# A change to a kernel

A Trainium2 kernel in raw Bass. Each change is traced through the code before it is run; then its result is given, and at the end why.

## The inputs

From the reference program:

~~~python
kernel_name = 'mk_adj_preln_d4_adj_r2_9d6167'
~~~

The reference program's inputs, by name, type and shape:

~~~text
x: float32 [4096, 128]
adj: float32 [4096, 4096]
L0_gnn_t: float32 [1]
L0_gnn_alpha: float32 [1]
L0_gnn_W: float32 [128, 128]
L0_gnn_b: float32 [128]
L1_gnn_ff0_w: float32 [2, 128, 128]
L1_gnn_ff1_w: float32 [2, 128, 128]
L1_gnn_attn_w: float32 [2, 256]
L1_gnn_g1: float32 [128]
L1_gnn_b1: float32 [128]
L1_gnn_g2: float32 [128]
L1_gnn_b2: float32 [128]
L2_gnn_cmt_weight: float32 [4096]
L2_gnn_W: float32 [128, 128]
L2_gnn_a: float32 [256]
~~~

## The kernel

This version passes the check below. Parts that the changes do not touch are left out, as marked.

~~~python
from contextlib import ExitStack
import concourse.bass as bass
from concourse import mybir
P = 128
ALU = mybir.AluOpType
ACT = mybir.ActivationFunctionType
F32 = mybir.dt.float32
U8 = mybir.dt.uint8
AX_X = mybir.AxisListType.X
EPS = 1e-5
class Steps:
    def __init__(self, eng, sem):
        self.eng, self.sem, self.done, self.extra = eng, sem, 0, None
    def mark(self, ins):
        ins.then_inc(self.sem, 1)
        self.done += 1
    def wait(self):
        self.eng.wait_ge(self.sem, self.done if self.extra is None else self.extra + self.done)
    def then(self, ins):
        self.mark(ins)
        self.wait()
    def enter(self, turn, per_turn):
        self.start, self.per_turn, self.extra = self.done, per_turn, turn * per_turn
    def leave(self, turns):
        assert self.done - self.start == self.per_turn, (self.done - self.start, self.per_turn)
        self.done, self.extra = self.start + self.per_turn * turns, None
def graph_layers(nc, x, adj, adj_t, diag, alpha, w0_t, bias0, ff0, ff0_t, ff1_t, attn, g1, b1, g2, b2,
                 w2, w2_t, a2, out, kept0):
    N, D = x.shape
    T = N // P
    Q = 4
    S = T // Q
    QC = S * P
    DW = D + 1
    PW = D + 4
    HEADS = 2
    BANK = 512
    NB = (S + 2) // 3
    STREAM = 4
    DEEP = 8
    EB = 3
    WEIGHTS = 15
    with ExitStack() as ctx:
        def sb(name, shape, dt=F32):
            return ctx.enter_context(nc.sbuf_tensor(name, shape, dt))
        def sem(name):
            return ctx.enter_context(nc.semaphore(name))
        mask = sb("mask", [P, T * N], U8)
        X = sb("X", [P, T, D])
        G = sb("G", [P, 2, T, DW])
        ring = sb("ring", [P, 5, QC])
        U = sb("U", [P, S * DW])
        V = sb("V", [P, S, D])
# ... lines 54 to 70 left out
        R = ring[:, 0, :]
        E = [ring[:, 1 + i, :] for i in range(EB)]
# ... lines 73 to 95 left out
        acc = ctx.enter_context(nc.psum_tensor("acc", [P, NB, BANK], F32))
        turn = ctx.enter_context(nc.psum_tensor("turn", [P, 2 * BANK], F32))
        mix = ctx.enter_context(nc.psum_tensor("mix", [P, NB, BANK], F32))
# ... lines 99 to 101 left out
        SLOPE = {1: 0.01, 2: 0.01, 3: 0.2}
        rank = {1: score1[:, :, 0], 2: score1[:, :, 1], 3: score2[:, :, 0]}
        row = {1: score1[:, :, 2], 2: score1[:, :, 3], 3: score2[:, :, 1]}
        EARLY = T - S
        early_top = {1: 1, 3: 4}
        late_top = {1: 2, 2: 3, 3: 5}
# ... lines 108 to 118 left out
        f_turned, f_wide, f_projected, f_placed = sem("f_turned"), sem("f_wide"), sem("f_projected"), sem("f_placed")
        top_placed, top_spread, bias_made, row_shifted = sem("top_placed"), sem("top_spread"), sem("bias_made"), sem("row_shifted")
        rq_shifted, fix_made = sem("rq_shifted"), sem("fix_made")
        v_made, w_made, r_made, g_scaled = sem("v_made"), sem("w_made"), sem("r_made"), sem("g_scaled")
# ... lines 123 to 135 left out
        block = ctx.enter_context(nc.Block())
        def fixed(v):
            return isinstance(v, int)
        def span(t, start, n):
            return t[:, start:start + n] if fixed(start) else t[:, bass.ds(start, n)]
        def blocks(t, q, n=S, at=0):
            return span(t, q * S + at, n)
        def width(b):
            return min(3, S - 3 * b)
        def quarters(eng, first, last, body, steps=None, per_turn=0):
            with eng.Fori(first, last + 1) as q:
                if steps:
                    steps.enter(q - first if first else q, per_turn)
                body(q)
            if steps:
                steps.leave(last + 1 - first)
        def wait(eng, signal, count):
            if not fixed(count) or count > 0:
                eng.wait_ge(signal, count)
        @block.sync
        def _(sp):
            def load_x(q):
                sp.dma_start(X[:, q * S:(q + 1) * S, :],
                             x[q * QC:(q + 1) * QC, :].rearrange("(s p) d -> p s d", p=P)).then_inc(x_loaded[q], 16)
            def stream(src, slots, loaded, used, h, q, some=range(T)):
                L = len(loaded)
# ... lines 162 to 170 left out
            def layer0(q, some=range(T)):
                stream(adj_t, lambda s: ring[:, s, :], slot_loaded, slot_used, 0, q, some)
            def layer3(q):
                stream(adj, lambda s: stream3[:, s, :], deep_loaded, deep_used, 4, q)
# ... lines 175 to 195 left out
            def bring_back(q):
                sp.wait_ge(ff_done, q + Q + 1)
                sp.dma_start(flat, span(kept0, q * QC, QC)).then_inc(back, 16)
            quarters(sp, 0, Q - 1, bring_back)
            sp.wait_ge(e_made, 3 * Q * T)
            layer3(0)
            quarters(sp, 1, Q - 1, layer3)
            sp.wait_ge(stored, 16 * Q)
        @block.gpsimd
        def _(pool):
            nc.gpsimd.memset(ident[:, :], 0.0).then_inc(ident_zero, 1)
            pool.wait_ge(ident_zero, 1)
            nc.gpsimd.affine_select(out=ident[:, :], in_=ident[:, :], compare_op=ALU.not_equal, fill=1.0,
                                    base=0, pattern=[[-1, P]], channel_multiplier=1).then_inc(consts_made, 1)
        @block.tensor
        def _(pe):
            def products(n, k, lhs, g, done, fix):
                for s in range(S):
                    b = s // 3
                    if fix and k == EARLY and s % 3 == 0:
                        pe.wait_ge(acc_scaled, fix * NB - NB + b + 1)
                    if k == 0 and s % 3 == 0:
                        wait(pe, acc_taken, n * NB - NB + b + 1 if not (fixed(n) and n == 0) else 0)
                    mm = pe.matmul(acc[:, b, (s % 3) * DW:(s % 3) * DW + DW], lhs[:, s * P:(s + 1) * P], g,
                                   start=(k == 0 and s % 3 == 0), stop=(k == T - 1), skip_group_check=True)
                    if k == T - 1 and (s % 3 == 2 or s == S - 1):
                        mm.then_inc(acc_summed[b], 1)
                    elif s == S - 1:
                        mm.then_inc(done, 1)
                    elif fix and k == EARLY - 1 and s % 3 == 2:
                        mm.then_inc(acc_paused[b], 1)
            def spread(col, dst):
                return pe.transpose(dst, col.broadcast_to([P, P]), ident[:, :])
            def turn_v():
                for s in range(S):
                    mm = pe.transpose(turn[:, s * P:(s + 1) * P], V[:, s, :], ident[:, :])
                return mm
            def feed(p, weights, wide, spreads, posts):
                def turned():
                    pe.wait_ge(f_norm, p + 1)
                    wait(pe, rows_kept, spreads)
                    turn_v().then_inc(f_turned, 1)
                def project():
                    pe.wait_ge(f_wide, p + 1)
                    wait(pe, f_placed, p)
                    wait(pe, post_done, posts)
                    for s in range(S):
                        mm = pe.matmul(mix[:, s // 3, (s % 3) * PW:(s % 3) * PW + wide],
                                       U[:, s * P:(s + 1) * P], weights, start=True, stop=True,
                                       skip_group_check=True)
                    mm.then_inc(f_projected, 1)
                return turned, project
            def post1(j, spreads, feeds):
                def turned():
                    pe.wait_ge(n_norm, j + 1)
                    pe.wait_ge(rows_kept, spreads)
                    turn_v().then_inc(n_turned, 1)
                def apply(h):
                    pe.wait_ge(n_wide, j + 1)
                    pe.wait_ge(f_placed, feeds)
                    for s in range(S):
                        mm = pe.matmul(mixed[:, s * P:(s + 1) * P], U[:, s * P:(s + 1) * P], ff1T[:, h, :],
                                       start=True, stop=True, skip_group_check=True)
                    mm.then_inc(ff_done, 1)
                return turned, apply
            def spread_top(i):
                pe.wait_ge(top_placed, i)
                spread(top, one).then_inc(top_spread, 1)
            def spread_rows(m):
                pe.wait_ge(rq_ready, m + 1)
                wait(pe, rows_kept, m)
                for s in range(S):
                    mm = spread(rq[:, s:s + 1], turn[:, s * P:(s + 1) * P])
                mm.then_inc(rows_spread, 1)
            def run(h, q, hooks):
                n = q + h * Q
                for k in range(T):
                    if h == 0:
                        pe.wait_ge(slot_loaded[k % STREAM], (q * (T // STREAM) + k // STREAM + 1) * 16)
                        pe.wait_ge(mask_made, q * T + k + 1)
                        if fixed(q) and q == 0 and k % S == 0:
                            pe.wait_ge(f_placed, k // S + 1)
                        lhs, used = ring[:, k % STREAM, :], slot_used
                    elif h == 4:
                        pe.wait_ge(deep_loaded[k % DEEP], (q * (T // DEEP) + k // DEEP + 1) * 16)
                        if fixed(q) and q == 0 and k % S == 0:
                            pe.wait_ge(f_norm, 4 * Q + k // S + 1)
                        lhs, used = stream3[:, k % DEEP, :], deep_used
                    else:
                        pe.wait_ge(e_made, (n - Q) * T + k + 1)
                        if fixed(q) and q == 0 and k % S == 0:
                            pe.wait_ge(g_scaled, (h - 1) * Q + k // S + 1)
                        lhs, used = E[k % EB], e_used
                        if k == 0 and h != 2 and not (fixed(q) and q == 0):
                            pe.wait_ge(fixed_v, fixes[h])
                    products(n, k, lhs, G[:, h % 2, k, :], used, fixes[h] if h in fixes and fixed(q) and q == 0 else 0)
                    if k in hooks:
                        hooks[k]()
            pe.wait_ge(consts_made, 1)
            pe.wait_ge(w0_loaded, 16)
            own = [feed(p, w0T, D, 0, 0) for p in range(Q)]
            own[0][0]()
            own[0][1]()
            def scores_behind_projections():
                pe.wait_ge(weights_loaded, 16 * WEIGHTS)
                pe.wait_ge(f_placed, Q)
                for h, raw in enumerate(ff0raw + [w2raw]):
                    mm = pe.matmul(one[:, 2 * h:2 * h + 2], raw, attnc[:, 2 * h:2 * h + 2], start=True, stop=True,
                                   skip_group_check=True)
                mm.then_inc(qv_summed, 1)
            run(0, 0, {2: own[1][0], 4: own[1][1], 9: own[2][0], 12: own[2][1], 17: own[3][0], 20: own[3][1],
                       28: scores_behind_projections})
            def stage0(q, more={}):
                turned, project = feed(Q + q - 1, proj1, PW, 0, q)
                run(0, q, {19: turned, 22: project} | more)
            pe.wait_ge(qv_placed, 1)
            quarters(pe, 1, Q - 2, stage0)
            stage0(Q - 1, {25: lambda: spread_top(early_top[1]), 28: lambda: spread_rows(0)})
            def stage1(q):
                m = q + kept_rows[1]
                first = fixed(q) and q == 0
                turned, project = feed(q + 2 * Q, ff0T1, D, m, q + Q)
                if first:
                    own = feed(2 * Q - 1, proj1, PW, 1, Q)
                    hooks = {13: own[0], 15: own[1], 18: lambda: spread_top(late_top[1]), 21: lambda: spread_rows(1),
                             24: lambda: spread_top(late_top[2]), 27: turned, 30: project, 31: lambda: spread_rows(m)}
                else:
                    rows_turned, apply = post1(q - 1, m, q + 2 * Q)
                    hooks = {11: rows_turned, 13: lambda: apply(0), 22: turned, 26: project, 28: lambda: spread_rows(m)}
                run(1, q, hooks)
            stage1(0)
            quarters(pe, 1, Q - 1, stage1)
            def stage2(q):
                m = q + kept_rows[2]
                first = fixed(q) and q == 0
                rows_turned, apply = post1(q - 1 + Q, m, 3 * Q if first else q - 1 + 3 * Q)
                hooks = {11: rows_turned, 13: lambda: apply(0 if first else 1)}
                if not first:
                    turned, project = feed(q - 1 + 3 * Q, proj2, D + 2, m, q + 2 * Q)
                    hooks.update({25: turned, 28: project})
                if fixed(q) and q == Q - 1:
                    hooks[30] = lambda: spread_top(early_top[3])
                    hooks[31] = lambda: spread_rows(m)
                else:
                    hooks[30] = lambda: spread_rows(m)
                run(2, q, hooks)
            stage2(0)
            pe.wait_ge(qv2_placed, 1)
            quarters(pe, 1, Q - 2, stage2)
            stage2(Q - 1)
            def spread_mean():
                pe.wait_ge(mean_ready, 1)
                pe.wait_ge(f_placed, 4 * Q)
                pe.matmul(mixed[:, 0:D], hmean.broadcast_to([P, P]), proj2[:, 0:D], start=True, stop=True)\
                    .then_inc(mean_spread, 1)
            rows_turned, apply = post1(2 * Q - 1, kept_rows[3] - 1, 4 * Q - 1)
            turned, project = feed(4 * Q - 1, proj2, D + 2, kept_rows[3] - 1, 3 * Q)
            run(3, 0, {9: rows_turned, 11: lambda: apply(1), 18: turned, 20: project,
                       22: lambda: spread_top(late_top[3]), 23: lambda: spread_rows(kept_rows[3] - 1), 26: spread_mean,
                       28: lambda: spread_rows(kept_rows[3])})
            def stage3(q):
                run(3, q, {28: lambda: spread_rows(q + kept_rows[3])})
            quarters(pe, 1, Q - 2, stage3)
            run(3, Q - 1, {})
            run(4, 0, {})
            quarters(pe, 1, Q - 1, lambda q: run(4, q, {}))
        @block.scalar
        def _(act):
            def settle():
                act.copy(seen, ident[:, 0:1])
            def normalise(dst, src, mul, add, func, done):
                for s in range(S):
                    ins = act.activation(dst(s), src(s), func, bias=add(s), scale=mul(s))
                if done is not None:
                    ins.then_inc(done, 1)
            def local(t):
                return lambda s: t[:, s:s + 1]
            def of_v(s):
                return V[:, s, :]
            def deviation(got, n, done):
                act.wait_ge(got, n)
                act.activation(dev[:, :], var[:, :], ACT.Sqrt).then_inc(done, 1)
            def widen(got, n, done, scale_=None, bias_=None, halves=None):
                act.wait_ge(got, n)
                for c in range(2):
                    src, dst = turn[:, c * BANK:(c + 1) * BANK], U[:, c * BANK:(c + 1) * BANK]
                    if halves is not None:
                        ins = act.activation(dst, src, ACT.Identity, accum_out=hpart[c])
                    elif scale_ is not None:
                        ins = act.activation(dst, src, ACT.Identity, bias=bias_, scale=scale_)
                    else:
                        ins = act.copy(dst, src)
                ins.then_inc(done, 1)
            def feed(h, p, q, posts=0):
                def of_x(s):
                    return blocks(X, q, 1, s)[:, 0, :]
                if h == 2:
                    act.wait_ge(rows_kept, 1)
                    def known(i):
                        return lambda s: blocks(norms[:, i, :], q, 1, s)
                    wait(act, saved, 0 if fixed(q) and q == 0 else q * 16)
                    settle()
                    normalise(of_v, of_x, known(0), known(1), ACT.Relu, f2_in)
                    act.wait_ge(f2_in, q + Q + 1)
                    normalise(of_v, of_v, known(2), known(3), ACT.Identity, f_norm)
                else:
                    deviation(f_var, p - Q + 1 if h > 2 else p + 1, f_dev)
                    act.wait_ge(f_scale, p - Q + 1 if h > 2 else p + 1)
                    settle()
                    if h == 4:
                        normalise(lambda s: blocks(G[:, 0, :, :], q, 1, s)[:, 0, 0:D], of_x, local(scale), local(shift),
                                  ACT.Relu, f_norm)
                        return
                    normalise(of_v, of_x, local(scale), local(shift), ACT.Relu, f2_in if h == 1 else f_norm)
                    if h == 1:
                        deviation(f2_var, q + 1, f2_dev)
                        act.wait_ge(f2_scale, q + 1)
                        normalise(of_v, of_v, local(scale), local(shift), ACT.Identity, f_norm)
                if h in (1, 2):
                    widen(f_turned, p + 1, f_wide, g1c, b1c)
                elif h == 3:
                    wait(act, half_summed, 0 if fixed(q) and q == 0 else q * 1)
                    widen(f_turned, p + 1, f_wide, halves=True)
                else:
                    widen(f_turned, p + 1, f_wide)
                act.wait_ge(f_projected, p + 1)
                for b in range(NB):
                    c = width(b)
                    got = mix[:, b, 0:c * PW].rearrange("p (s d) -> p s d", d=PW)
                    ins = act.copy(blocks(G[:, h % 2, :, :], q, c, 3 * b)[:, :, 0:D], got[:, :, 0:D])
                    if h == 1:
                        ins = act.copy(blocks(score1, q, c, 3 * b), got[:, :, D:D + 4])
                    if h == 3:
                        ins = act.copy(blocks(score2, q, c, 3 * b), got[:, :, D:D + 2])
                ins.then_inc(f_placed, 1)
            def early_exponentials(h):
                s_ = SLOPE[h]
                act.wait_ge(bias_made, early_top[h])
                act.activation(G[:, h % 2, 0:EARLY, D], rank[h][:, 0:EARLY], ACT.Exp, bias=vbias, scale=s_).then_inc(v_made, 1)
                act.activation(rank[h][:, 0:EARLY], rank[h][:, 0:EARLY], ACT.Exp, bias=wbias, scale=1.0 - s_).then_inc(w_made, 1)
                act.wait_ge(rq_shifted, fixes[h])
                act.activation(rq[:, :], rq[:, :], ACT.Exp, scale=-(1.0 - s_)).then_inc(rq_ready, 1)
            def exponentials(h):
                s_ = SLOPE[h]
                lo = EARLY if h in fixes else 0
                act.wait_ge(bias_made, late_top[h])
                act.activation(G[:, h % 2, lo:T, D], rank[h][:, lo:T], ACT.Exp, bias=vbias, scale=s_).then_inc(v_made, 1)
                act.activation(rank[h][:, lo:T], rank[h][:, lo:T], ACT.Exp, bias=wbias, scale=1.0 - s_).then_inc(w_made, 1)
                act.wait_ge(row_shifted, h)
                act.activation(row[h], row[h], ACT.Exp, scale=-(1.0 - s_)).then_inc(r_made, 1)
            def late_rows(h):
                s_ = SLOPE[h]
                exponentials(h)
                act.wait_ge(fall_made, fixes[h])
                act.activation(fold, fold, ACT.Exp).then_inc(fold_made, 1)
                rows_columns(kept_rows[h] - 1, h, 0)
                act.activation(vfix, fall, ACT.Exp, scale=s_)
                act.activation(wfix, fall, ACT.Exp, scale=1.0 - s_).then_inc(fix_made, 1)
                act.wait_ge(rows_spread, kept_rows[h])
                act.wait_ge(e_made, (h - 1) * Q * T + EARLY)
                rows_out()
            def put_right(h):
                act.wait_ge(fix_made, fixes[h])
                act.activation(rank[h][:, 0:EARLY], rank[h][:, 0:EARLY], ACT.Copy, scale=wfix).then_inc(fixed_w, 1)
                act.wait_ge(e_used, (h - 1) * Q * (T - 1) + EARLY)
                for c in range(Q - 1):
                    g = G[:, h % 2, c * S:(c + 1) * S, :]
                    ins = act.activation(g, g, ACT.Copy, scale=vfix)
                ins.then_inc(fixed_v, 1)
            def rows_columns(m, h, q):
                if fixed(q) and q == 0:
                    act.wait_ge(r_made, h)
                wait(act, rows_spread, m)
                act.copy(rq[:, :], blocks(row[h], q)).then_inc(rq_ready, 1)
            def rows_out():
                act.copy(R[:, 0:BANK], turn[:, 0:BANK])
                act.copy(R[:, BANK:2 * BANK], turn[:, BANK:2 * BANK]).then_inc(rows_kept, 1)
            def rows_copy(h, q):
                act.wait_ge(rows_spread, q + kept_rows[h])
                act.wait_ge(e_made, (q + (h - 1) * Q) * T)
                rows_out()
            def next_rows(h, q):
                rows_columns(q + kept_rows[h] - 1, h, q)
                rows_copy(h, q)
            def divide(n, lonely=None):
                act.wait_ge(inv_ready, n + 1)
                settle()
                if lonely is not None:
                    normalise(of_v, lambda s: lonely, local(zero), lambda s: 0.0, ACT.Copy, None)
                normalise(lambda s: U3[:, s, 0:D], lambda s: U3[:, s, 0:D], local(inv), lambda s: 0.0, ACT.Copy, divided)
            def layer_input(q):
                settle()
                normalise(of_v, lambda s: blocks(X, q, 1, s)[:, 0, :],
                          lambda s: blocks(norms[:, 0, :], q, 1, s), lambda s: blocks(norms[:, 1, :], q, 1, s),
                          ACT.Relu, None)
            def take(n):
                wait(act, post_done, n)
                for b in range(NB):
                    w = width(b) * DW
                    act.wait_ge(acc_summed[b], n + 1)
                    act.copy(U[:, b * 3 * DW:b * 3 * DW + w], acc[:, b, 0:w]).then_inc(acc_taken, 1)
            def post1(h, q):
                j = q + h * Q
                take(j + Q)
                divide(j + Q)
                deviation(n_var, j + 1, n_dev)
                act.wait_ge(n_scale, j + 1)
                normalise(of_v, lambda s: U3[:, s, 0:D], local(scale), local(shift), ACT.Identity, n_norm)
                act.wait_ge(n_norm, j + 1)
                widen(n_turned, j + 1, n_wide, g2c, b2c)
                act.wait_ge(ff_done, j + 1)
                act.activation(V[:, :, :], mixed3, ACT.Exp)
                act.activation(mixed3, mixed3, ACT.Relu).then_inc(exp_made, 1)
                if h == 0:
                    act.wait_ge(post_done, j + Q + 1)
                    act.activation(V[:, :, :], V[:, :, :], ACT.Copy, bias=-1.0, scale=1.0 / HEADS).then_inc(half_made, 1)
                    act.wait_ge(half_made, q + 1)
                    act.dma_start(span(kept0, q * QC, QC), V[:, :, :].rearrange("p s d -> p (s d)")).then_inc(saved, 16)
            act.wait_ge(consts_made, 1)
            for q in range(Q):
                act.wait_ge(x_loaded[q], 16)
                feed(0, q, q)
            def post0(q):
                act.wait_ge(f_turned, q + Q)
                settle()
                act.activation(V[:, :, :], blocks(G[:, 0, :, :], q)[:, :, 0:D], ACT.Copy, scale=restc).then_inc(own_made, 1)
                take(q)
                divide(q)
            def stage0(q):
                post0(q - 1)
                act.wait_ge(post_done, q)
                feed(1, q - 1 + Q, q - 1)
            act.wait_ge(weights_loaded, 16 * WEIGHTS)
            act.wait_ge(qv_placed, 1)
            quarters(act, 1, Q - 1, stage0)
            early_exponentials(1)
            act.wait_ge(rows_spread, 1)
            act.wait_ge(slot_used, (Q - 1) * (T - 1) + T - STREAM + 1)
            rows_out()
            post0(Q - 1)
            act.wait_ge(post_done, Q)
            feed(1, 2 * Q - 1, Q - 1)
            late_rows(1)
            exponentials(2)
            feed(2, 2 * Q, 0)
            layer_input(0)
            put_right(1)
            next_rows(1, 1)
            def stage1(q):
                post1(0, q - 1)
                feed(2, q + 2 * Q, q)
                layer_input(q)
                next_rows(1, q + 1)
            quarters(act, 1, Q - 2, stage1)
            post1(0, Q - 2)
            feed(2, 3 * Q - 1, Q - 1)
            layer_input(Q - 1)
            next_rows(2, 0)
            post1(0, Q - 1)
            act.wait_ge(saved, 16 * Q)
            layer_input(0)
            next_rows(2, 1)
            def stage2(q, rows=True):
                post1(1, q - 1)
                act.wait_ge(post_done, q + 2 * Q)
                feed(3, q - 1 + 3 * Q, q - 1)
                if not (fixed(q) and q == Q):
                    layer_input(q)
                if rows:
                    next_rows(2, q + 1)
            quarters(act, 1, Q - 2, stage2)
            stage2(Q - 1, rows=False)
            early_exponentials(3)
            act.wait_ge(rows_spread, kept_rows[3] - 1)
            act.wait_ge(e_made, 2 * Q * T)
            rows_out()
            stage2(Q, rows=False)
            late_rows(3)
            put_right(3)
            next_rows(3, 1)
            def stage3(q, rows=True):
                n = q - 1 + 3 * Q
                take(n)
                divide(n, mean2)
                act.wait_ge(post_done, q + 3 * Q)
                feed(4, q - 1 + 4 * Q, q - 1)
                if rows:
                    next_rows(3, q + 1)
            act.wait_ge(mean_kept, 1)
            quarters(act, 1, Q - 2, stage3)
            stage3(Q - 1, rows=False)
            stage3(Q, rows=False)
            def store(q):
                take(q + 4 * Q)
                act.wait_ge(post_done, q + 4 * Q + 1)
                act.dma_start(span(out.rearrange("(t p) d -> p t d", p=P), q * S, S), V[:, :, :]).then_inc(stored, 16)
            quarters(act, 0, Q - 1, store)
        @block.vector
        def _(dve):
            st = Steps(dve, dve_step)
            STAGE0, STAGE1, STAGE2, STAGE3 = 20, 5, 12, 7
            V3 = V[:, :, :]
            Uf = U3[:, :, 0:D]
            Ud = U3[:, :, D]
            def wide(t):
                return t[:, :].unsqueeze(2).broadcast_to([P, S, D])
            def statistics(src, made):
                def half():
                    for s in range(S // 2):
                        dve.bn_stats(stats[:, s, :], src(s))
                def rest():
                    for s in range(S // 2, S):
                        ins = dve.bn_stats(stats[:, s, :], src(s))
                    st.then(ins)
                    dve.tensor_tensor(twice, stats[:, :, 1], stats[:, :, 4], ALU.add)
                    dve.tensor_tensor(apart, stats[:, :, 1], stats[:, :, 4], ALU.subtract)
                    st.then(dve.tensor_tensor(squares, stats[:, :, 2], stats[:, :, 5], ALU.add))
                    dve.tensor_scalar(mean[:, :], twice, 0.5, None, ALU.mult)
                    dve.tensor_tensor(apart, apart, apart, ALU.mult)
                    st.then(dve.tensor_scalar(squares, squares, 1.0 / D, EPS, ALU.mult, ALU.add))
                    dve.scalar_tensor_tensor(var[:, :], apart, 0.25, squares, ALU.mult, ALU.add).then_inc(made, 1)
                return [half, rest]
            def scales(got, n, done, keep=None):
                dve.wait_ge(got, n)
                st.then(dve.reciprocal(scale[:, :], dev[:, :]))
                if keep is not None:
                    i, q = keep
                    st.mark(dve.tensor_copy(blocks(norms[:, i, :], q), scale[:, :]))
                ins = dve.scalar_tensor_tensor(shift[:, :], mean[:, :], -1.0, scale[:, :], ALU.mult, ALU.mult)
                if keep is not None:
                    st.then(ins)
                    ins = dve.tensor_copy(blocks(norms[:, i + 1, :], q), shift[:, :])
                ins.then_inc(done, 1)
            def feed(h, p, q):
                c = p - Q + 1 if h > 2 else p + 1
                def first_scales():
                    wait(dve, f_norm, p)
                    scales(f_dev, c, f_scale, keep=(0, q) if h == 1 else None)
                def input_ready():
                    dve.wait_ge(f2_in, q + 1)
                def second_scales():
                    scales(f2_dev, q + 1, f2_scale, keep=(2, q))
                def halves():
                    dve.wait_ge(f_wide, p + 1)
                    wait(dve, half_summed, 0 if fixed(q) and q == 0 else q * 1)
                    dve.scalar_tensor_tensor(hmean, hpart[0], hpart[1], hmean, ALU.add, ALU.add).then_inc(half_summed, 1)
                steps = statistics(lambda s: blocks(X, q, 1, s)[:, 0, :], f_var) + [first_scales]
                if h == 1:
                    half, rest = statistics(of_v, f2_var)
                    steps += [lambda: (input_ready(), half()), rest, second_scales]
                if h == 3:
                    steps += [halves]
                return steps
            def of_v(s):
                return V[:, s, :]
            def early_of(h):
                def first():
                    dve.wait_ge(f_placed, (2 * Q if h == 1 else 4 * Q) - 1)
                    dve.reduce_max(top, rank[h][:, 0:EARLY], AX_X).then_inc(top_placed, 1)
                def second():
                    i = early_top[h]
                    dve.wait_ge(top_spread, i)
                    wait(dve, w_made, i - 1)
                    st.then(dve.reduce_max(first_top, one, AX_X))
                    biases(h, first_top)
                    wait(dve, rows_spread, kept_rows[h] - 2)
                    dve.tensor_scalar(rq[:, :], row[h][:, 0:S], first_top, 0.0, ALU.add, ALU.max).then_inc(rq_shifted, 1)
                return [first, second]
            def biases(h, largest):
                dve.tensor_scalar(vbias, largest, -SLOPE[h], None, ALU.mult)
                dve.tensor_scalar(wbias, largest, -(1.0 - SLOPE[h]), None, ALU.mult).then_inc(bias_made, 1)
            def top_of(h):
                late = h in fixes
                def first():
                    dve.wait_ge(f_placed, 2 * Q if h < 3 else 4 * Q)
                    dve.reduce_max(top, rank[h][:, EARLY if late else 0:T], AX_X).then_inc(top_placed, 1)
                def second():
                    i = late_top[h]
                    dve.wait_ge(top_spread, i)
                    dve.wait_ge(w_made, i - 1)
                    if late:
                        dve.wait_ge(fold_made, fixes[h] - 1) if fixes[h] > 1 else None
                    st.then(dve.reduce_max(bigc, one, AX_X))
                    if late:
                        st.then(dve.tensor_tensor(bigc, bigc, first_top, ALU.max))
                    biases(h, bigc)
                    if late:
                        a = row[h][:, 0:S]
                        dve.tensor_tensor(fall, first_top, bigc, ALU.subtract)
                        dve.tensor_scalar(fold, a, first_top, None, ALU.add)
                        st.then(dve.tensor_scalar(later, a, bigc, None, ALU.add))
                        dve.scalar_tensor_tensor(fold, fold, SLOPE[h], fold, ALU.mult, ALU.max)
                        st.then(dve.scalar_tensor_tensor(later, later, SLOPE[h], later, ALU.mult, ALU.max))
                        dve.tensor_tensor(fold, fold, later, ALU.subtract).then_inc(fall_made, 1)
                    dve.tensor_scalar(row[h], row[h], bigc, 0.0, ALU.add, ALU.max).then_inc(row_shifted, 1)
                return [first, second]
            def scale_sums(h):
                dve.wait_ge(fold_made, fixes[h])
                for b in range(NB):
                    if b < NB - 1:
                        dve.wait_ge(acc_paused[b], fixes[h])
                    else:
                        dve.wait_ge(e_used, (h - 1) * Q * (T - 1) + EARLY)
                    c = width(b)
                    sums = acc[:, b, 0:c * DW].rearrange("p (s d) -> p s d", d=DW)
                    f = fold[:, 3 * b:3 * b + c].unsqueeze(2).broadcast_to([P, c, DW])
                    dve.tensor_tensor(sums, sums, f, ALU.mult).then_inc(acc_scaled, 1)
            def scale_g(h, part):
                if part == 0:
                    dve.wait_ge(v_made, early_top[h] if h in fixes else late_top[h])
                elif part == Q - 1:
                    dve.wait_ge(v_made, late_top[h])
                gp = G[:, h % 2, part * S:(part + 1) * S, :]
                v = gp[:, :, D:D + 1].broadcast_to([P, S, D])
                dve.tensor_tensor(gp[:, :, 0:D], gp[:, :, 0:D], v, ALU.mult).then_inc(g_scaled, 1)
            def run(h, q, hooks):
                m = q + (h - 1) * Q
                early = fixed(q) and q == 0 and h in fixes
                dve.wait_ge(rows_kept, q + kept_rows[h] - (1 if early else 0))
                if early:
                    dve.wait_ge(w_made, early_top[h])
                elif fixed(q) and q == 0:
                    dve.wait_ge(w_made, late_top[h])
                elif h in fixes:
                    dve.wait_ge(fixed_w, fixes[h])
                for k in range(T):
                    if early and k == EARLY:
                        dve.wait_ge(rows_kept, kept_rows[h])
                        dve.wait_ge(w_made, late_top[h])
                    if k >= EB:
                        dve.wait_ge(e_used, m * (T - 1) + k - EB + 1)
                    elif fixed(q) and m == 0:
                        if k < EB - 1:
                            dve.wait_ge(slot_used, Q * (T - 1) - 1 + k)
                        else:
                            dve.wait_ge(acc_summed[NB - 1], Q)
                    elif k == 0:
                        wait(dve, e_used, m * (T - 1))
                    elif k == 1:
                        dve.wait_ge(acc_summed[NB - 1], m + Q)
                    dve.scalar_tensor_tensor(E[k % EB], R, rank[h][:, k:k + 1], span(mask, q * QC + k * N, QC),
                                             ALU.max, ALU.mult).then_inc(e_made, 1)
                    if k in hooks:
                        hooks[k]()
            def diagonal(q, s):
                return span(mask, q * (S * (N + P)) + s * (N + P), P)
            def at(ks, steps):
                assert len(ks) == len(steps)
                return dict(zip(ks, steps))
# ... lines 745 to 751 left out
            for q in range(1, Q):
                dve.wait_ge(x_loaded[q], 16)
            def masks(q, hooks):
                for k in range(T):
                    dve.wait_ge(slot_loaded[k % STREAM], (q * (T // STREAM) + k // STREAM + 1) * 16)
# ... lines 757 to 772 left out
            def post0(q):
                def divisors():
                    dve.wait_ge(acc_taken, (q + 1) * NB)
                    st.then(dve.tensor_scalar(inv[:, :], Ud, alphac, restc, ALU.mult, ALU.add))
                    st.then(dve.tensor_scalar(zero[:, :], inv[:, :], 0.0, None, ALU.is_equal))
                    st.then(dve.tensor_tensor(inv[:, :], inv[:, :], zero[:, :], ALU.add))
                    st.mark(dve.reciprocal(inv[:, :], inv[:, :]))
                    st.then(dve.tensor_scalar(zero[:, :], zero[:, :], -1.0, 1.0, ALU.mult, ALU.add))
                    st.then(dve.tensor_tensor(inv[:, :], inv[:, :], zero[:, :], ALU.mult))
                    dve.wait_ge(own_made, q + 1)
                    dve.scalar_tensor_tensor(Uf, Uf, alphac, V3, ALU.mult, ALU.add).then_inc(inv_ready, 1)
                def bias():
                    dve.wait_ge(divided, q + 1)
                    st.then(dve.tensor_tensor(Uf, Uf, bias0_b.unsqueeze(1).broadcast_to([P, S, D]), ALU.add))
                def add():
                    dve.scalar_tensor_tensor(blocks(X, q), Uf, 0.0, blocks(X, q), ALU.max, ALU.add)\
                        .then_inc(post_done, 1)
                    dve.wait_ge(post_done, q + 1)
                def self_loops():
                    dve.wait_ge(mask_made, (q + 1) * T)
                    for s in range(S):
                        ins = dve.tensor_tensor(diagonal(q, s), diagonal(q, s), ident[:, :], ALU.max)
                    st.mark(ins)
                return [divisors, bias, add, self_loops]
            def stage0(q, more={}):
                post, fed = post0(q - 1), feed(1, q - 1 + Q, q - 1)
                masks(q, at([1, 4, 5, 17, 6, 7, 9, 12, 13, 15], post + fed) | more)
            quarters(dve, 1, Q - 2, stage0, st, STAGE0)
            early = early_of(1)
            stage0(Q - 1, {27: early[0], 29: early[1], 30: lambda: scale_g(1, 0), 31: lambda: scale_g(1, 1)})
            def post1(h, q):
                j = q + h * Q
                n = j + Q
                def divisors():
                    dve.wait_ge(acc_taken, (n + 1) * NB)
                    dve.reciprocal(inv[:, :], Ud).then_inc(inv_ready, 1)
                def residual():
                    dve.wait_ge(divided, n + 1)
                    st.then(dve.tensor_tensor(Uf, Uf, V3, ALU.add))
                def scal():
                    if h == 0:
                        dve.wait_ge(f_norm, q + 2 * Q + 1)
                    else:
                        dve.wait_ge(f_norm, q + 3 * Q)
                    scales(n_dev, j + 1, n_scale)
                def elu():
                    dve.wait_ge(exp_made, j + 1)
                    ins = dve.scalar_tensor_tensor(V3, V3, 1.0, mixed3, ALU.min, ALU.add)
                    if h == 0:
                        ins.then_inc(post_done, 1)
                    else:
                        st.mark(ins)
                def both():
                    dve.wait_ge(back, 16 * (q + 1))
                    st.wait()
                    st.then(dve.scalar_tensor_tensor(V3, V3, 1.0 / HEADS, kept, ALU.mult, ALU.add))
                def add():
                    dve.tensor_tensor(blocks(X, q), blocks(X, q), V3, ALU.add).then_inc(post_done, 1)
                    dve.wait_ge(post_done, n + 1)
                def own_pattern():
                    dve.wait_ge(e_made, (n - Q + 1) * T)
                    for s in range(S):
                        ins = dve.scalar_tensor_tensor(diagonal(q, s), ident[:, :], blocks(dsub, q, 1, s),
                                                       diagonal(q, s), ALU.mult, ALU.add)
                    st.mark(ins)
                steps = [divisors, residual] + statistics(lambda s: U3[:, s, 0:D], n_var) + [scal, elu]
                return steps if h == 0 else steps + [both, add, own_pattern]
            def scaling(h):
                return {3 + S * (i - 1): lambda i=i: scale_g(h, i) for i in range(1, Q)}
            late, other, last = top_of(1), top_of(2), post0(Q - 1)
            run(1, 0, at([1, 3, 5, 6, 7, 9, 12, 13, 15, 20, 22, 23, 25, 27, 29, 31, 10],
                         last[:-1] + feed(1, 2 * Q - 1, Q - 1) + late
                         + [lambda: scale_g(1, Q - 1), lambda: scale_sums(1)] + other + last[-1:] + [lambda: scale_g(1, 2)]))
            quarters(dve, 1, Q - 1, lambda q: run(1, q, at([1, 4, 6, 8, 10, 18], post1(0, q - 1))), st, STAGE1)
            dve.wait_ge(f_placed, 3 * Q)
            scale_g(2, 0)
            run(2, 0, at([1, 4, 6, 8, 10, 18], post1(0, Q - 1)) | scaling(2))
            dve.wait_ge(w2_loaded, 16)
            dve.tensor_copy(proj2[:, D:D + 1], qv[:, 5:6])
            dve.tensor_copy(proj2[:, D + 1:D + 2], qv[:, 4:5]).then_inc(qv2_placed, 1)
            def stage2(q):
                run(2, q, at([1, 4, 5, 7, 9, 17, 18, 19, 13, 20, 21, 23, 30],
                             post1(1, q - 1) + feed(3, q - 1 + 3 * Q, q - 1)))
            quarters(dve, 1, Q - 2, stage2, st, STAGE2)
            stage2(Q - 1)
            for step in early_of(3):
                step()
            scale_g(3, 0)
            def mean_of_all():
                dve.wait_ge(half_summed, Q)
                dve.tensor_scalar(hmean, hmean, 1.0 / N, None, ALU.mult).then_inc(mean_ready, 1)
            def keep_mean():
                dve.wait_ge(mean_spread, 1)
                dve.tensor_copy(mean2, mixed[:, 0:D]).then_inc(mean_kept, 1)
            last, late = post1(1, Q - 1), top_of(3)
            run(3, 0, at([1, 4, 5, 6, 8, 13, 14, 15, 16, 17, 18, 20, 21, 22, 23, 25, 27, 28, 30, 2, 10],
                         last[:-1] + feed(3, 4 * Q - 1, Q - 1) + late
                         + [lambda: scale_g(3, Q - 1), lambda: scale_sums(3), mean_of_all, keep_mean]
                         + [lambda: st.mark(dve.memset(G[:, 0, :, D], 1.0)) or last[-1](),
                            lambda: scale_g(3, 1), lambda: scale_g(3, 2)]))
            def post2(q):
                def divisors():
                    dve.wait_ge(acc_taken, (q + 3 * Q + 1) * NB)
                    st.then(dve.tensor_scalar(zero[:, :], Ud, 0.0, None, ALU.is_equal))
                    st.then(dve.tensor_tensor(inv[:, :], Ud, zero[:, :], ALU.add))
                    dve.reciprocal(inv[:, :], inv[:, :]).then_inc(inv_ready, 1)
                def sum_():
                    dve.wait_ge(divided, q + 3 * Q + 1)
                    st.then(dve.tensor_tensor(Uf, Uf, V3, ALU.add))
                def add():
                    dve.scalar_tensor_tensor(blocks(X, q), Uf, 0.0, blocks(X, q), ALU.max, ALU.add)\
                        .then_inc(post_done, 1)
                    dve.wait_ge(post_done, q + 3 * Q + 1)
                return [divisors, sum_, add]
            def stage3(q):
                run(3, q, at([1, 4, 6, 8, 11, 13], post2(q - 1) + feed(4, q - 1 + 4 * Q, q - 1)))
            quarters(dve, 1, Q - 2, stage3, st, STAGE3)
            stage3(Q - 1)
            for step in post2(Q - 1) + feed(4, 5 * Q - 1, Q - 1):
                step()
            def post3(q):
                dve.wait_ge(acc_taken, (q + 4 * Q + 1) * NB)
# ... lines 895 to 899 left out
                st.then(dve.tensor_tensor(Uf, Uf, wide(inv), ALU.mult))
                if not fixed(q):
                    dve.wait_ge(stored, q * 16)
                dve.tensor_tensor(V3, Uf, blocks(X, q), ALU.add).then_inc(post_done, 1)
            post3(0)
            quarters(dve, 1, Q - 1, post3, st, 6)
def kernel(**inputs):
    import numpy as np
    import concourse.bacc as bacc
    from concourse.bass_utils import run_bass_kernel_spmd
    nc = bacc.Bacc("TRN2", target_bir_lowering=False, num_devices=1)
    g = {k: np.asarray(v) for k, v in inputs.items()}
    given = {
# ... lines 913 to 921 left out
    for name, a in given.items():
        a = np.ascontiguousarray(a)
        arrays[f"in_{name}"] = a
        args.append(nc.dram_tensor(f"in_{name}", a.shape, mybir.dt.from_np(a.dtype), kind="ExternalInput").ap())
    args.append(nc.dram_tensor("out_x", g["x"].shape, F32, kind="ExternalOutput").ap())
    args.append(nc.dram_tensor("kept0", (P, g["x"].size // P), F32, kind="Internal").ap())
# ... lines 928 to 931 left out
~~~

## The check

Each version is built for the chip and then run in the instruction-level simulator with its race detector on. The run must end, and the outputs must be finite and agree with the reference within bounds. A version can fail by a data race, a semaphore race, a deadlock, NaN or inf, wrong values, a read of memory that it has not written, or a refusal by the build. The simulator fills memory that was never written with NaN and refuses most reads of bytes that still belong to an earlier tile. The race detector takes semaphore waits and drains, with what follows from them, as order. Queue order serves between TensorE's matmuls and transposes, except in the row-tile case below; on another engine it does not order a compute instruction's write after an earlier compute instruction's read, whatever the distance. It also counts as data races, when nothing orders them, two engines on one PSUM bank and 32-partition quadrant, reads included; two matmuls from different row tiles of one tiling mode into one bank and quadrant; and two Pool instructions in which different Q7 cores both read or both write the same 16 partitions, the cores being counted from each operand's start partition. A wait on an engine's compute instruction covers its earlier compute instructions. Most reads of SBUF or PSUM bytes last written under another tensor's name are refused, padding included.

## Change 1, to the kernel above

~~~diff
--- before.py
+++ after.py
@@ -237,6 +237,8 @@
                     turn_v().then_inc(f_turned, 1)
                 def project():
                     pe.wait_ge(f_wide, p + 1)
+                    if fixed(p) and p == 2 * Q:
+                        pe.wait_ge(bias_made, late_top[2])
                     wait(pe, f_placed, p)
                     wait(pe, post_done, posts)
                     for s in range(S):
@@ -261,7 +263,8 @@
             def spread_top(i):
                 pe.wait_ge(top_placed, i)
                 spread(top, one).then_inc(top_spread, 1)
-            def spread_rows(m):
+            def spread_rows(m, feeds=0):
+                wait(pe, f_wide, feeds)
                 pe.wait_ge(rq_ready, m + 1)
                 wait(pe, rows_kept, m)
                 for s in range(S):
@@ -317,11 +320,11 @@
                 turned, project = feed(q + 2 * Q, ff0T1, D, m, q + Q)
                 if first:
                     own = feed(2 * Q - 1, proj1, PW, 1, Q)
-                    hooks = {13: own[0], 15: own[1], 18: lambda: spread_top(late_top[1]), 21: lambda: spread_rows(1),
-                             24: lambda: spread_top(late_top[2]), 27: turned, 30: project, 31: lambda: spread_rows(m)}
+                    hooks = {16: own[0], 18: own[1], 20: lambda: spread_top(late_top[1]), 22: lambda: spread_rows(1),
+                             25: lambda: spread_top(late_top[2]), 27: turned, 29: lambda: spread_rows(m, 2 * Q + 1), 30: project}
                 else:
                     rows_turned, apply = post1(q - 1, m, q + 2 * Q)
-                    hooks = {11: rows_turned, 13: lambda: apply(0), 22: turned, 26: project, 28: lambda: spread_rows(m)}
+                    hooks = {10: rows_turned, 12: lambda: apply(0), 23: turned, 26: project, 27: lambda: spread_rows(m, q + 2 * Q + 1)}
                 run(1, q, hooks)
             stage1(0)
             quarters(pe, 1, Q - 1, stage1)
@@ -329,15 +332,15 @@
                 m = q + kept_rows[2]
                 first = fixed(q) and q == 0
                 rows_turned, apply = post1(q - 1 + Q, m, 3 * Q if first else q - 1 + 3 * Q)
-                hooks = {11: rows_turned, 13: lambda: apply(0 if first else 1)}
+                hooks = {10: rows_turned, 12: lambda: apply(0 if first else 1)}
                 if not first:
                     turned, project = feed(q - 1 + 3 * Q, proj2, D + 2, m, q + 2 * Q)
-                    hooks.update({25: turned, 28: project})
+                    hooks.update({24: turned, 26 if fixed(q) else 29: project})
                 if fixed(q) and q == Q - 1:
                     hooks[30] = lambda: spread_top(early_top[3])
                     hooks[31] = lambda: spread_rows(m)
                 else:
-                    hooks[30] = lambda: spread_rows(m)
+                    hooks[27] = lambda: spread_rows(m, 0 if first else q + 3 * Q)
                 run(2, q, hooks)
             stage2(0)
             pe.wait_ge(qv2_placed, 1)
@@ -386,7 +389,7 @@
                     else:
                         ins = act.copy(dst, src)
                 ins.then_inc(done, 1)
-            def feed(h, p, q, posts=0):
+            def feed(h, p, q, between=()):
                 def of_x(s):
                     return blocks(X, q, 1, s)[:, 0, :]
                 if h == 2:
@@ -418,6 +421,8 @@
                     widen(f_turned, p + 1, f_wide, halves=True)
                 else:
                     widen(f_turned, p + 1, f_wide)
+                for step in between:
+                    step()
                 act.wait_ge(f_projected, p + 1)
                 for b in range(NB):
                     c = width(b)
@@ -474,9 +479,8 @@
                 act.wait_ge(rows_spread, q + kept_rows[h])
                 act.wait_ge(e_made, (q + (h - 1) * Q) * T)
                 rows_out()
-            def next_rows(h, q):
+            def next_columns(h, q):
                 rows_columns(q + kept_rows[h] - 1, h, q)
-                rows_copy(h, q)
             def divide(n, lonely=None):
                 act.wait_ge(inv_ready, n + 1)
                 settle()
@@ -537,50 +541,48 @@
             feed(1, 2 * Q - 1, Q - 1)
             late_rows(1)
             exponentials(2)
-            feed(2, 2 * Q, 0)
-            layer_input(0)
-            put_right(1)
-            next_rows(1, 1)
-            def stage1(q):
+            next_columns(1, 1)
+            feed(2, 2 * Q, 0, [lambda: put_right(1), lambda: layer_input(0), lambda: rows_copy(1, 1)])
+            def stage1(q, following):
+                next_columns(*following)
                 post1(0, q - 1)
-                feed(2, q + 2 * Q, q)
-                layer_input(q)
-                next_rows(1, q + 1)
-            quarters(act, 1, Q - 2, stage1)
-            post1(0, Q - 2)
-            feed(2, 3 * Q - 1, Q - 1)
-            layer_input(Q - 1)
-            next_rows(2, 0)
+                feed(2, q + 2 * Q, q, [lambda: layer_input(q), lambda: rows_copy(*following)])
+            exponentials(2)
+            quarters(act, 1, Q - 2, lambda q: stage1(q, (1, q + 1)))
+            stage1(Q - 1, (2, 0))
+            next_columns(2, 1)
             post1(0, Q - 1)
             act.wait_ge(saved, 16 * Q)
             layer_input(0)
-            next_rows(2, 1)
-            def stage2(q, rows=True):
+            rows_copy(2, 1)
+            def stage2(q, between):
                 post1(1, q - 1)
                 act.wait_ge(post_done, q + 2 * Q)
-                feed(3, q - 1 + 3 * Q, q - 1)
-                if not (fixed(q) and q == Q):
-                    layer_input(q)
-                if rows:
-                    next_rows(2, q + 1)
-            quarters(act, 1, Q - 2, stage2)
-            stage2(Q - 1, rows=False)
+                feed(3, q - 1 + 3 * Q, q - 1, between)
+            def stage2_rows(q):
+                next_columns(2, q + 1)
+                stage2(q, [lambda: layer_input(q), lambda: rows_copy(2, q + 1)])
+            quarters(act, 1, Q - 2, stage2_rows)
+            stage2(Q - 1, [lambda: layer_input(Q - 1)])
             early_exponentials(3)
             act.wait_ge(rows_spread, kept_rows[3] - 1)
             act.wait_ge(e_made, 2 * Q * T)
             rows_out()
-            stage2(Q, rows=False)
+            stage2(Q, [])
             late_rows(3)
+            next_columns(3, 1)
             put_right(3)
-            next_rows(3, 1)
+            rows_copy(3, 1)
             def stage3(q, rows=True):
                 n = q - 1 + 3 * Q
+                if rows:
+                    next_columns(3, q + 1)
                 take(n)
                 divide(n, mean2)
                 act.wait_ge(post_done, q + 3 * Q)
                 feed(4, q - 1 + 4 * Q, q - 1)
                 if rows:
-                    next_rows(3, q + 1)
+                    rows_copy(3, q + 1)
             act.wait_ge(mean_kept, 1)
             quarters(act, 1, Q - 2, stage3)
             stage3(Q - 1, rows=False)
@@ -838,20 +840,20 @@
                 steps = [divisors, residual] + statistics(lambda s: U3[:, s, 0:D], n_var) + [scal, elu]
                 return steps if h == 0 else steps + [both, add, own_pattern]
             def scaling(h):
-                return {3 + S * (i - 1): lambda i=i: scale_g(h, i) for i in range(1, Q)}
+                return {2 + 5 * (i - 1): lambda i=i: scale_g(h, i) for i in range(1, Q)}
             late, other, last = top_of(1), top_of(2), post0(Q - 1)
-            run(1, 0, at([1, 3, 5, 6, 7, 9, 12, 13, 15, 20, 22, 23, 25, 27, 29, 31, 10],
+            run(1, 0, at([1, 3, 5, 6, 7, 9, 12, 13, 15, 21, 22, 23, 25, 26, 28, 31, 10],
                          last[:-1] + feed(1, 2 * Q - 1, Q - 1) + late
                          + [lambda: scale_g(1, Q - 1), lambda: scale_sums(1)] + other + last[-1:] + [lambda: scale_g(1, 2)]))
-            quarters(dve, 1, Q - 1, lambda q: run(1, q, at([1, 4, 6, 8, 10, 18], post1(0, q - 1))), st, STAGE1)
+            quarters(dve, 1, Q - 1, lambda q: run(1, q, at([1, 3, 4, 6, 8, 16], post1(0, q - 1))), st, STAGE1)
             dve.wait_ge(f_placed, 3 * Q)
             scale_g(2, 0)
-            run(2, 0, at([1, 4, 6, 8, 10, 18], post1(0, Q - 1)) | scaling(2))
+            run(2, 0, at([1, 3, 4, 6, 8, 16], post1(0, Q - 1)) | scaling(2))
             dve.wait_ge(w2_loaded, 16)
             dve.tensor_copy(proj2[:, D:D + 1], qv[:, 5:6])
             dve.tensor_copy(proj2[:, D + 1:D + 2], qv[:, 4:5]).then_inc(qv2_placed, 1)
             def stage2(q):
-                run(2, q, at([1, 4, 5, 7, 9, 17, 18, 19, 13, 20, 21, 23, 30],
+                run(2, q, at([1, 3, 4, 6, 8, 15, 16, 18, 11, 19, 21, 23, 28],
                              post1(1, q - 1) + feed(3, q - 1 + 3 * Q, q - 1)))
             quarters(dve, 1, Q - 2, stage2, st, STAGE2)
             stage2(Q - 1)
@@ -865,7 +867,7 @@
                 dve.wait_ge(mean_spread, 1)
                 dve.tensor_copy(mean2, mixed[:, 0:D]).then_inc(mean_kept, 1)
             last, late = post1(1, Q - 1), top_of(3)
-            run(3, 0, at([1, 4, 5, 6, 8, 13, 14, 15, 16, 17, 18, 20, 21, 22, 23, 25, 27, 28, 30, 2, 10],
+            run(3, 0, at([1, 3, 4, 6, 8, 14, 15, 16, 17, 18, 20, 21, 22, 23, 24, 25, 27, 28, 30, 2, 10],
                          last[:-1] + feed(3, 4 * Q - 1, Q - 1) + late
                          + [lambda: scale_g(3, Q - 1), lambda: scale_sums(3), mean_of_all, keep_mean]
                          + [lambda: st.mark(dve.memset(G[:, 0, :, D], 1.0)) or last[-1](),
~~~

### Trace

1. Hunks in order.
- PE `feed.project`: at `p == 2 * Q`, a wait on `bias_made`.
- PE `spread_rows(m, feeds)`: an optional wait on `f_wide`, since `turn` is rewritten.
- PE stage1 and stage2 hooks: new k positions; `spread_rows` moves ahead of `project` at some trips.
- ACT `feed`: `between` steps run after `widen`, before `f_projected`.
- ACT `next_rows` becomes `next_columns` (`rq`, `rq_ready`); `rows_copy` (`R`, `turn`, `rows_kept`) is called apart.
- ACT main sequence: `next_columns` moves earlier; `put_right`, `layer_input` and `rows_copy` go into `between`; a `+exponentials(2)` line is added before the stage1 loop.
- DVE: hook positions in `scaling`, run(1), run(2), stage2 and run(3).

2. Constants: `early_top = {1: 1, 3: 4}` and `late_top = {1: 2, 2: 3, 3: 5}` are printed. `Q = 4` and T = N // P = 4096 // 128, so T = 32, S = 8, EARLY = 24. The lines holding `kept_rows` and `fixes` are left out; the `spread_rows` calls fit kept_rows = 2, 6, 11 and fixes = 1, 2.

3. `project` at p = 8 waits `bias_made >= 3`. That needs DVE `other[1]`, now the hook at k = 28. E[28] needs `e_used` 26, meaning PE products through k = 25. PE has by then passed k = 25 and issued `spread_top(3)`, whose `top_placed` 3 comes from the DVE hook at 26, needing only `e_used` 24. No cycle there.

4. Does the PE hook at 27 hang? `turned` waits `f_norm` 9 and `rows_kept` 2. ACT reaches `feed(2, 8, 0)` after `late_rows(1)`, `exponentials(2)` (bias_made 3, row_shifted 2, both from DVE k = 28) and `next_columns(1, 1)` (rows_spread 2). None needs PE past 27. Then the hook at 29, `spread_rows(2, 9)`, needs `f_wide` 9, `rq_ready` 3 and `rows_kept` 2; all come before `put_right`. `rows_copy(1, 1)` needs `rows_spread` 3 and `e_made` 32; E[31] needs `e_used` 29, so PE through k = 28. `project` at 30 precedes ACT's `f_projected` wait and depends on nothing after it. The trip runs on.

5. Is `turn` overwritten while `widen` reads it? At `spread_rows(m, 9)` the `f_wide` 9 wait covers both halves read. For q = 2 in stage1 the wait is f_wide 11, which is p + 1 for p = 10. In stage2 dynamic trips it is q + 12, equal to p + 1 with p = q + 11. In stage2(0) feeds is 0, but `apply` at 12 waited `n_wide` earlier on PE. At stage2(3) `rq_ready` comes from `early_exponentials(3)`, behind that feed's `widen`. `turn` is covered in each case.

6. Does `layer_input` inside `between` overwrite `V` under the transposes? `widen` waited `f_turned` p + 1, and `turn_v` increments that on its last transpose. `rows_copy` overwrites `R` only after `e_made` of the whole previous quarter. `put_right(1)` now comes before the feed's `f_projected` wait, but DVE run(1,1) still waits `fixed_w` and PE still waits `fixed_v`. These moves hold.

7. The added `exponentials(2)`. The hunk's context lines are `feed(1, 2 * Q - 1, Q - 1)`, `late_rows(1)`, `exponentials(2)`; the last has no minus sign. The header counts 48 new lines, and 48 result with both calls kept. So `exponentials(2)` runs twice on ACT: once before `next_columns(1, 1)`, and once after `feed(2, 2 * Q, 0, ...)`.

8. Effect on values. The first call makes `rank[2] <- exp((1-s) rank + wbias)` and `row[2] <- exp(-(1-s) row)` in place. The second reads those results and exponentiates again, and rebuilds `G[:, 0, 0:T, D]` from the already exponentiated `rank[2]`. First inner results are at most about 1, so everything stays finite, but attention 2's weights become wrong. The second call's waits `bias_made >= 3` and `row_shifted >= 2` are already met, so no hang. The two calls are ordered by ACT's own `f2_in >= q + Q + 1` wait in the feed between, which covers the earlier ACT instructions.

9. Effect on counts. `v_made` and `w_made` were 1 (early 1), 2 (late 1), 3 (layer 2), 4 (early 3), 5 (late 3). Now 4 is reached by the second `exponentials(2)`, while early 3 brings 5 and late 3 brings 6. `r_made` likewise reaches 3 before layer 3's row is made.

10. Who waits on those? After `early_of(3)`, DVE runs `scale_g(3, 0)`: `dve.wait_ge(v_made, early_top[h])`, i.e. `v_made >= 4`. This is already true since layer 1. It then reads `gp[:, :, D:D + 1]` of `G[:, 1, 0:8, :]`. ACT writes `G[:, 1, 0:24, D]` in `early_exponentials(3)` after `bias_made >= 4`, which DVE raises in `early_of(3).second` just before. Does another wait close it? Between `biases(3, first_top)` and the tensor_tensor, DVE waits only `rows_spread >= kept_rows[3] - 2` (an older spread, needed before ACT gets there) and `v_made >= 4`. Neither follows the new exponential. ACT's write and DVE's read of the same column have no order; a stale layer-1 column can be used.

11. Other stale waits. `run(3, 0)` waits `w_made >= 4`, but its preceding `rows_kept` wait follows ACT's `early_exponentials(3)` and covers the rank. At k = 24, `w_made >= 5` is met by early 3, but `rows_kept >= kept_rows[3]` follows `late_rows`, so it holds too. `scale_g(3, 3)` at hook 24 waits `v_made >= 5`, met by the early exponentials, and so can precede the late write of `G[:, 1, 24:32, D]`; PE's `spread_rows` and the `rows_kept` wait at k = 24 come first, though, and cover that write. `rows_columns(..., 3, 0)` waits `r_made >= 3`, met early, so ACT copies `row[3]` straight after its own Exp without a completion wait. The Trainium skill's Vector engine page measured such same-engine reads stale, a ScalarE accumulator result used as the next op's `scale` among them.

12. Remaining DVE hooks: run(1) keeps 17 keys for 17 steps. stage2 has 13 keys for 13 steps; `at` asserts the match. Step totals per turn are unchanged.

13. Weighing. The duplicated `exponentials(2)` gives wrong finite numbers on every schedule, visible only in the final comparison. Before that, its extra `v_made` increment releases `scale_g(3, 0)` against ACT's write of the same `G` column, with no wait between them; the race detector meets that during the run. The forecast is a data race, with wrong values behind it.

Verdict before the run: it fails with a data race (chance of passing: 3 in 100).

### Result

The version failed with a data race.

~~~text
RaceCondition: Single-core race (core 0)
WRITE(G) without proper synchronization with prior op READ(G) which is DVE instruction #947, but this WRITE is only synchronized with DVE instructions through #945.
Prior Instruction I-9091 : DVE TensorTensor wait:S[v_made]>=4 out=[dt.float32@G_set+4128:[[8256, 128], [129, 8], [1, 128]]] in=[dt.float32@G_set+4128:[[8256, 128], [129, 8], [1, 128]], dt.float32@G_set+4256:[[8256, 128], [129, 8], [0, 128]]] op=AluOpType.mult  update:S[g_scaled]++1
Current Instruction I-6868 : ACT Activation wait:S[bias_made]>=4 out=[dt.float32@G_set+4256:[[8256, 128], [129, 24]]] in=[dt.float32@score2_set:[[64, 128], [2, 24]], dt.float32@cols_set+9:[[32, 128], [1, 1]], 0.2, 0] func=ActivationFunctionType.Exp  update:S[v_made]++1
~~~

## Trying a fix

Steps 7, 9 and 10 found it: the added second `exponentials(2)` pre-pays `v_made` 4, so DVE I-9091 (#947, `scale_g(3, 0)`) reads column D of `G` unordered with ACT I-6868, the early Exp, synchronized only through #945. Removing that added call also restores `w_made`, `r_made` and layer 2's values.

~~~diff
--- before.py
+++ after.py
@@ -548,5 +548,4 @@
                 post1(0, q - 1)
                 feed(2, q + 2 * Q, q, [lambda: layer_input(q), lambda: rows_copy(*following)])
-            exponentials(2)
             quarters(act, 1, Q - 2, lambda q: stage1(q, (1, q + 1)))
             stage1(Q - 1, (2, 0))
~~~

With one call left, `v_made` 4 comes only from `early_exponentials(3)`, so `scale_g(3, 0)` waits for the write it reads; 5 again means the late one. The kept call still precedes the first feed, after `bias_made` 3. No step count changes. The risk is a second fault in the moved `turn`, `V` or `rq` accesses that this race hid; their waits, recounted, hold. Chance of passing: 89 in 100.

The patched version passed the check.

The pass confirms that one `exponentials(2)` call removes the race; the patched version was not run on a chip. The patch cures the fault and adds no wait. It gives up only the added position after `feed(2, 2 * Q, 0, ...)`. Deleting the earlier call instead would also restore the counts by the code, and would keep that position. No run tested the moved hooks and `between` steps one by one.

## Why change 1 failed

The deciding rule comes from the code: `v_made` is a running count, and each wait on it assumes one increment per exponential step. Before the change the increments were early 1, late 1, layer 2, early 3 and late 3, so the fourth was the increment of the very write that `scale_g(3, 0)` has to follow.

A chip would be harmed: its engines are ordered only by semaphores, so DVE could scale by a stale column, and by the code layer 2's weights are exponentiated twice (not run).

The trace in hindsight. Steps 7, 9 and 10 decided it, and they hold: two `exponentials(2)` calls, `v_made` reaching 4 early, and `scale_g(3, 0)` unprotected against ACT's write.

Step 11 is false in "ACT copies `row[3]` straight after its own Exp". In `late_rows` the `fold` Exp stands between the two, so one ACT instruction intervenes. The early-met `r_made >= 3` wait is real, but the result does not settle whether that read is flagged.

Step 2 inferred `kept_rows` and `fixes` from the `spread_rows` calls, as their lines are left out.

The failing run stopped at the race and did not show the wrong layer-2 values of step 8. The patched version has neither them nor the early `r_made` count, since it makes one call.

To carry over. When a change moves a step that increments counted semaphores, check that the old call is gone, then recount every later absolute wait on those semaphores, because one extra increment can release a later wait before the step that it names.
